# A change to a kernel

A Trainium2 kernel in raw Bass. Each change is traced through the code before it is run; then its result is given, and at the end why.

## The inputs

From the reference program:

~~~python
kernel_name = 'mk_perceiver_d1_seqx_r8_099cb9'
~~~

The reference program's inputs, by name, type and shape:

~~~text
x: float32 [8, 32, 512]
ctx_4096: float32 [8, 512, 512]
L0_xattn_Wq: float32 [1536, 512]
L0_xattn_Wk: float32 [384, 512]
L0_xattn_Wv: float32 [384, 512]
L0_xattn_Wo: float32 [512, 1536]
L0_attn_wq_a: float32 [192, 512]
L0_attn_q_norm_w: float32 [192]
L0_attn_wq_b: float32 [6144, 192]
L0_attn_wkv_a: float32 [128, 512]
L0_attn_kv_norm_w: float32 [64]
L0_attn_wkv_b: float32 [8192, 64]
L0_attn_wo: float32 [512, 4096]
L0_ffn_weight: float16 [512, 512]
L0_ffn_bias: float16 [1, 512]
~~~

## The kernel

This version passes the check below. Parts that the changes do not touch are left out, as marked.

~~~python
from contextlib import ExitStack
import numpy as np
import concourse.bass as bass
from concourse import mybir
ALU = mybir.AluOpType
ACT = mybir.ActivationFunctionType
AX = mybir.AxisListType
F32 = mybir.dt.float32
F32R = mybir.dt.float32r
F16 = mybir.dt.float16
P = 128
B, S, D = 8, 32, 512
TOK = B * S
TT = TOK // P
KC = D // P
CTX = 512
H, KV, HD = 16, 4, 96
G = H // KV
KVD = KV * HD
KEYS = CTX + S
HALF = KEYS // 2
NK = KVD // P
NV = CTX // P
NU = NK + NV
OT = H * HD // P
OG = OT // KV
XSCALE = 1.0 / float(np.sqrt(np.float32(HD)))
NH, NOPE, ROPE, VD = 32, 128, 64, 128
QL, KL = 192, 64
QB = QL - P
LAT = QL + KL + ROPE
MSCALE = 1.0 / float(np.sqrt(np.float32(NOPE + ROPE)))
LN_EPS, RMS_EPS = 1e-5, 1e-6
PAIRS = (B - 4) // 2
WARM = 5
B_PROJ, B_S, B_LAT, B_PAIR = 0, 2, 4, 6
B_TURN, B_OUT = 6, 7
NPAIR = NH // 2
RC = NH // 2 * ROPE
NQUAD = NH // 4
HP = NPAIR // 2
PARTNER = [i ^ 16 for i in range(32)]
def is_first(b):
    return isinstance(b, int) and b == 0
def left(b):
    return B - 1 - b if isinstance(b, int) else B
def each_batch(engine, step):
    step(0, 0)
    with engine.Fori(0, PAIRS) as i:
        for u in (1, 2):
            step(2 * i + u, u % 2)
    for b in range(2 * PAIRS + 1, B):
        step(b, b % 2)
def blocks_of(j):
    out, r = [], 0
    while r < P:
        head, at = divmod(P * j + r, HD)
        n = min(HD - at, P - r)
        out.append((r, head, at, n))
        r += n
    return out
def bits(halves):
    return halves.bitcast(F32)
def build(nc, A, out):
    with ExitStack() as ctx:
        def sb(name, shape, dt=F32, scope=ctx):
            return scope.enter_context(nc.sbuf_tensor(name, shape, dt))
        def sem(name):
            return ctx.enter_context(nc.semaphore(name))
        def overlay(region, nbytes, *groups):
            made = []
            for group in groups:
                with ExitStack() as scope:
                    made.append([sb(n, s, d, scope) for n, s, d in group])
            sb(region, [P, nbytes // 4])
            return made
        ps = ctx.enter_context(nc.psum_tensor("ps", [P, 8, 512], F32))
        xs = sb("xs", [P, TT, D])
# ... lines 79 to 87 left out
        bias = sb("bias", [P, D], F16)
# ... lines 89 to 95 left out
        (wq,), (kt1, v1, qc1, vlst, pt4), (wah, wal, was, mraw1, mraw2), (wo3, wf16, wf), (wc3,) = overlay(
            "r_wq", 32768,
            [("wq", [P, KC, H * HD], F32)],
            [("kt1", [HD, 2, KV, KEYS], F32R), ("v1", [P, NV + 1, KVD], F32), ("qc1", [HD, 2, H, S], F32R),
             ("vlst", [P, TT, KVD], F32), ("pt4", [P, P], F32)],
            [("wah", [P, NH, KL], F32R), ("wal", [P, NH, KL], F32R), ("was", [P, NH, KL], F32R),
# ... lines 102 to 104 left out
        (raw,), (woxr1,), (woxl1,), (qlah, qlal, qlbh, qlbl), (x3h, x3l) = overlay(
            "r_raw", 8192,
            [("raw", [P, KC, CTX], F32)], [("woxr1", [P, 4, D], F32)], [("woxl1", [P, 4, D], F32R)],
            [("qlah", [P, TOK], F32R), ("qlal", [P, TOK], F32R), ("qlbh", [P, TOK], F32R), ("qlbl", [P, TOK], F32R)],
            [("x3h", [P, KC, TOK], F32R), ("x3l", [P, KC, TOK], F32R)])
# ... lines 110 to 159 left out
        rope_scratch = nc.dram_tensor("rope_scratch", [2, 3, P, RC], F32, kind="Internal").ap()
        vlat = nc.dram_tensor("vlat_scratch", [TOK, KVD], F32, kind="Internal").ap()
        QPARTS = H * HD // 512
# ... lines 163 to 175 left out
        s_xn = sem("s_xn")
        s_xn_turned, s_xnT, s_xnT_low = sem("s_xn_turned"), sem("s_xnT"), sem("s_xnT_low")
# ... lines 178 to 183 left out
        s_k_high = sem("s_k_high")
        s_k_out, s_v_out = sem("s_k_out"), sem("s_v_out")
        s_keys = sem("s_keys")
        s_latent_keys = [sem(f"s_latent_keys{par}") for par in range(2)]
        s_latent_values = [sem(f"s_latent_values{par}") for par in range(2)]
        s_q_high, s_q_low = sem("s_q_high"), sem("s_q_low")
        s_scores, s_negmax, s_exps, s_probs, s_turned, s_probsT, s_probsT_lat, s_attended, s_attended_lat, s_placed = (
            sem(n) for n in ("s_scores", "s_negmax", "s_exps", "s_probs", "s_turned", "s_probsT", "s_probsT_lat",
                             "s_attended", "s_attended_lat", "s_placed"))
        s_wox_high, s_wox_low = sem("s_wox_high"), sem("s_wox_low")
        s_half_high, s_half_split, s_out_split = (
            sem(n) for n in ("s_half_high", "s_half_split", "s_out_split"))
        s_product = sem("s_product")
        s_residual = sem("s_residual")
        s_absorb_raw, s_absorb_out = sem("s_absorb_raw"), sem("s_absorb_out")
        s_absorbed, s_absorbed_high, s_absorbed_low = (
            sem(n) for n in ("s_absorbed", "s_absorbed_high", "s_absorbed_low"))
        s_rope_high, s_rope_low, s_rope_saved = sem("s_rope_high"), sem("s_rope_low"), sem("s_rope_saved")
        s_latents, s_squares, s_normed = sem("s_latents"), sem("s_squares"), sem("s_normed")
        s_latT, s_latT_high, s_latT_low = sem("s_latT"), sem("s_latT_high"), sem("s_latT_low")
        s_keyT, s_keyT_out, s_key_partner = sem("s_keyT"), sem("s_keyT_out"), sem("s_key_partner")
        s_queries, s_query_lat, s_rope_read = (
            sem(n) for n in ("s_queries", "s_query_lat", "s_rope_read"))
        s_mla_scores, s_mla_masked, s_mla_max, s_mla_shifted, s_mla_exps, s_mla_inverse, s_mla_probs, s_mla_probsT = (
            sem(n) for n in ("s_mla_scores", "s_mla_masked", "s_mla_max", "s_mla_shifted", "s_mla_exps",
                             "s_mla_inverse", "s_mla_probs", "s_mla_probsT"))
        s_weighted, s_weighted_high, s_weighted_low = (
            sem(n) for n in ("s_weighted", "s_weighted_high", "s_weighted_low"))
        s_combined, s_combined_high, s_combined_low = (
            sem(n) for n in ("s_combined", "s_combined_high", "s_combined_low"))
        s_wf_exact = sem("s_wf_exact")
        s_out = sem("s_out")
        mv = small[:, 0:4].rearrange("p (t c) -> p t c", t=TT)
        bns = small[:, 4:16].rearrange("p (t c) -> p t c", t=TT)
        va, sd, rr, nt = (small[:, 16 + 4 * i:20 + 4 * i] for i in range(4))
# ... lines 219 to 224 left out
        NPRO = NK + H * HD // P + TT
        QTILES = H * HD // P
        def cbank(p):
            if p < 6 or p == 8:
                return B_PAIR + p % 2
            return B_LAT + (p + (p > 8)) % 2
        def pbank(t):
            return B_PAIR + 1 - t
        def xbank(q):
            return 2 * (q % 2)
        def ybank(q):
            return 2 * (q % 2) + 1
        def of_batch(x, h, j):
            return x[:, HP * h:HP * h + HP, :].rearrange("p a (t j s) -> p j t a s", t=TT, j=4)[:, j]
        def kbank(b, par, j):
            return B_PROJ + (j if is_first(b) else (par + j) % 2)
        def sbank(g):
            return B_S + 2 * (g % 2)
        def latents_turned(g):
            return ps[:, sbank(g) + 1, HALF:HALF + P]
        def probs(g, first, last):
            return pr[:, S * g + first:S * g + last]
        def last_turned(i):
            return ps[:, (B_PROJ + 1, B_LAT)[i], 0:TOK].rearrange("p (k c) -> p k c", k=2)
        OPIECES = 1 + OG
        def vbank(b, par, i):
            return B_S + 1 if is_first(b) and i == 0 else B_PROJ + (par + NK + i) % 2
        KDMA, LKDMA = 16 * 6, 16 * 2
        @block.sync
        def _(sp):
            for k in range(KC):
                sp.dma_start(wst[:, 0, k, :], A["wkT"][:, k, :]).then_inc(s_wk[k], 16)
            sp.dma_start(wst[:, 1], A["wvT"]).then_inc(s_wv, 16)
            sp.dma_start(xs[:], A["x"].rearrange("(t p) d -> p t d", p=P)).then_inc(s_x, 16)
            for i in range(QPARTS):
                c = slice(512 * i, 512 * i + 512)
                sp.dma_start(wq[:, :, c], A["wqT"][:, :, c]).then_inc(s_wq[i], 16)
            def context(b):
                sp.wait_ge(s_ctx_low, KC * b)
                for k in range(KC):
                    sp.dma_start(raw[:, k, :], A["ctxT"][b][:, k, :]).then_inc(s_ctx[k], 16)
            def keys(b, par):
                for j in range(NK):
                    sp.wait_ge(s_k_out, NK * b + j + 1)
                    for r, g, at, n in blocks_of(j):
                        sp.dma_start(bits(kt[par][at:at + n, :, g, S:KEYS]),
                                     bits(kst[r:r + n, :, j, :])).then_inc(s_keys, 16)
            def latent_keys(b, par):
                for half in range(2):
                    sp.dma_start(bits(kt[par][:, half, :, 0:S]),
                                 bits(klat[:, half, :, bass.ds(S * b, S)])).then_inc(s_latent_keys[par], 16)
            def latent_values(b, par):
                for g in range(KV):
                    c = slice(HD * g, HD * g + HD)
                    sp.dma_start(vv[par][S * g:S * g + S, NV, c], vlat[bass.ds(S * b, S), c]
                                 ).then_inc(s_latent_values[par], 16)
# ... lines 281 to 301 left out
            def out_weights(n):
                sp.dma_start(woxr[n][:], A["woxT"][:, 4 * n:4 * n + 4, :]).then_inc(s_wox[n], 16)
            def rope_load(c):
                sp.dma_start(rope_raw[c][:], A["wqr"][c]).then_inc(s_rope_raw[c], 16)
            def rope_save(c):
                sp.wait_ge(s_rope_low, c + 1)
                sp.dma_start(rope_scratch[0, c], bits(rope_hi[c])).then_inc(s_rope_saved, 16)
                sp.dma_start(rope_scratch[1, c], bits(rope_lo[c][:])).then_inc(s_rope_saved, 16)
# ... lines 310 to 349 left out
            sp.wait_ge(s_rope_saved, 96)
            first, second = slice(0, NH // 2), slice(NH // 2, NH)
            for i, whole in enumerate((wrh, wrl)):
                for c, r in enumerate((first, second)):
                    sp.dma_start(bits(whole[:, r, :].rearrange("p h c -> p (h c)")), rope_scratch[i, c]
                                 ).then_inc(s_wr, 16)
            for i in range(2):
                for j, r in enumerate((first, second)):
                    sp.dma_start(bits(wrs[QB * i:QB * i + QB, r, :].rearrange("p h c -> p (h c)")),
                                 rope_scratch[i, 2, QB * j:QB * j + QB]).then_inc(s_wr, 16)
            sp.dma_start(wvn[:], A["wvn"]).then_inc(s_wvn, 16)
            sp.wait_ge(s_product, TT)
            sp.dma_start(wo0[:], A["wob"][:, 0:8, :]).then_inc(s_wo[0], 16)
            sp.dma_start(wo1[:], A["wob"][:, 8:16, :]).then_inc(s_wo[1], 16)
            sp.wait_ge(s_latents, TT)
            sp.dma_start(wo2[:], A["wob"][:, 16:24, :]).then_inc(s_wo[2], 16)
            sp.wait_ge(s_weighted, 1)
            sp.dma_start(wo3[:], A["wob"][:, 24:32, :]).then_inc(s_wo[3], 16)
            sp.dma_start(wf16[:], A["wfT"]).then_inc(s_wf, 16)
            for t in range(TT):
                sp.wait_ge(s_residual, 2 * TT + t + 1)
                sp.dma_start(out[P * t:P * t + P, :], xs[:, t, :]).then_inc(s_out, 16)
            sp.wait_ge(s_out, 16 * TT)
        @block.gpsimd
        def _(pool):
            def low(b, par, k):
                pool.wait_ge(s_ctx_high, KC * b + k + 1)
                pool.tensor_tensor(hl[par][:, k, :], raw[:, k, :], hh[par][:, k, :],
                                   ALU.subtract).then_inc(s_ctx_low, 1)
            def queries(b, par):
                pool.tensor_copy(qc[par][:, 0], qT[:, :, bass.ds(b * S, S)]).then_inc(s_q_high, 1)
            pool.memset(kpT[:], 0.0).then_inc(s_zeroed, 1)
            pool.memset(v0[:, NV, :], 0.0).then_inc(s_zeroed, 1)
            for k in range(KC):
                pool.wait_ge(s_wv_high, k + 1)
                pool.tensor_tensor(wvl[:, k, :], wst[:, 1, k, :], wvh[:, k, :], ALU.subtract).then_inc(s_wv_split, 1)
            for m in range(QTILES):
                c = slice(P * (m % 4), P * (m % 4) + P)
                pool.wait_ge(s_wq_high, m + 1)
                pool.tensor_tensor(hl1[:, :, c], wq[:, :, P * m:P * m + P], hh1[:, :, c],
                                   ALU.subtract).then_inc(s_wq_low, 1)
            pool.wait_ge(s_wq_low, QTILES)
            pool.memset(v1[:, NV, :], 0.0).then_inc(s_zeroed, 1)
            pool.wait_ge(s_q_high, 1)
            queries(1, 1)
            def ahead_of(b, par):
                if left(b) >= 2:
                    for k in range(KC):
                        low(b + 2, par, k)
                    pool.wait_ge(s_scores, KV * (b + 1))
                    queries(b + 2, par)
            def rope_low(c):
                pool.wait_ge(s_rope_high, c + 1)
                pool.tensor_tensor(rope_lo[c][:], rope_raw[c][:], rope_hi[c], ALU.subtract).then_inc(s_rope_low, 1)
            def wox_low(first, last):
                for i in range(first, last):
                    pool.wait_ge(s_wox_high, i + 1)
                    n, at = i // 4, i % 4
                    pool.tensor_tensor(woxl[n][:, at, :], woxr[n][:, at, :], woxh[n][:, at, :],
                                       ALU.subtract).then_inc(s_wox_low, 1)
            def half_low(i):
                c = slice(OT // 2 * i, OT // 2 * i + OT // 2)
                pool.wait_ge(s_half_high, i + 1)
                pool.tensor_tensor(ol[:, c, 0:P], outT[:, c, 0:P], oh[:, c, 0:P], ALU.subtract
                                   ).then_inc(s_half_split, 1)
            def beside(b, par):
                ahead_of(b, par)
                if is_first(b):
                    rope_low(0)
                    rope_low(1)
                if left(b) == 2:
                    rope_low(2)
# ... lines 422 to 426 left out
            def stat(tile):
                return tile.unsqueeze(2).to_broadcast([P, 16, 32])
            def shift(u):
                sc = pm[:, u, :].rearrange("p (a t) -> p a t", a=16)
                pool.wait_ge(s_mla_max, u + 1)
                pool.tensor_tensor(sc, sc, stat(mmx[u]), ALU.subtract).then_inc(s_mla_shifted, 1)
            def norm(u):
                sc = pm[:, u, :].rearrange("p (a t) -> p a t", a=16)
                pool.wait_ge(s_mla_inverse, u + 1)
                pool.tensor_tensor(sc, sc, stat(msum[u]), ALU.mult).then_inc(s_mla_probs, 1)
            shift(0)
            shift(1)
            norm(0)
            norm(1)
            shift(2)
            shift(3)
            norm(2)
            norm(3)
        @block.scalar
        def _(act):
            for k in range(KC):
                act.dma_start(raw[:, k, :], A["ctxT"][0][:, k, :]).then_inc(s_ctx[k], 16)
            for k in range(KC):
                act.wait_ge(s_ctx[k], 16)
                act.copy(hh0[:, k, :], raw[:, k, :]).then_inc(s_ctx_high, 1)
            act.dma_start(ident[:], A["ident"]).then_inc(s_const, 16)
            act.dma_start(ropek[:], A["ropek"]).then_inc(s_const, 16)
            act.dma_start(ropeq[:], A["ropeq"]).then_inc(s_const, 16)
            act.dma_start(cap[:], A["cap"]).then_inc(s_const, 16)
            act.dma_start(qnw[:], A["qnw"].partition_broadcast(P)).then_inc(s_const, 16)
            act.dma_start(kvnw[:], A["kvnw"].partition_broadcast(P)).then_inc(s_const, 16)
            act.dma_start(bias[:], A["bias"].partition_broadcast(P)).then_inc(s_const, 16)
            def root(n, lo, hi):
                act.wait_ge(s_var, n)
                act.activation(sd[:, lo:hi], va[:, lo:hi], ACT.Sqrt).then_inc(s_sd, 1)
            def rms_root(n, t):
                act.wait_ge(s_var, n)
                act.activation(sdb[:, 2 * t:2 * t + 2], vb[:, 2 * t:2 * t + 2], ACT.Sqrt).then_inc(s_sd, 1)
            def wox_high(first, last):
                for i in range(first, last):
                    n, at = i // 4, i % 4
                    if at == 0:
                        act.wait_ge(s_wox[n], 16)
                    if i == 4:
                        act.wait_ge(s_q_low, B)
                    if i == 8:
                        act.wait_ge(s_keys, KDMA * B)
                    act.copy(woxh[n][:, at, :], woxr[n][:, at, :]).then_inc(s_wox_high, 1)
            def half_high(i):
                if i == 0:
                    act.wait_ge(s_scores, KV * (B - 1))
                c = slice(OT // 2 * i, OT // 2 * i + OT // 2)
                act.copy(oh[:, c, 0:P], outT[:, c, 0:P]).then_inc(s_half_high, 1)
            def rope_high(c):
                act.wait_ge(s_rope_raw[c], 16)
                act.copy(rope_hi[c], rope_raw[c][:]).then_inc(s_rope_high, 1)
            def turn_out(n, bank, dst, first=0, last=TT):
                for t in range(first, last):
                    act.wait_ge(s_xn_turned, TT * n + t + 1)
                    act.copy(dst[:, :, P * t:P * t + P],
                             ps[:, bank + t, :].rearrange("p (k c) -> p k c", k=KC)).then_inc(s_xnT, 1)
            def v_out(b, par, i):
                n = NU * b + NK + i
                act.wait_ge(s_projected, n + 1)
                act.copy(vv[par][:, i, :], ps[:, vbank(b, par, i), 0:KVD]).then_inc(s_v_out, 1)
# ... lines 492 to 517 left out
            def k_high(b, par, j):
                if j == 0:
                    act.wait_ge(s_keys, KDMA * b)
                act.wait_ge(s_projected, NU * b + j + 1)
                act.copy(kst[:, 0, j, :], ps[:, kbank(b, par, j), :]).then_inc(s_k_high, 1)
            def exps(n, g):
                act.wait_ge(s_negmax, n + 1)
                act.activation(probs(g, 0, KEYS).rearrange("p (a k) -> p a k", a=2), ps[:, sbank(g):sbank(g) + 2, 0:HALF], ACT.Exp,
                               bias=nm[:, g:g + 1], accum_out=rs[:, g:g + 1]).then_inc(s_exps, 1)
            k_high(1, 1, 0)
            exps(0, 0)
# ... lines 529 to 565 left out
            def absorbed_high(m):
                bank = B_S if m % 2 == 0 else B_PAIR
                act.wait_ge(s_absorbed, m + 1)
                act.copy(wah[:, 8 * m:8 * m + 8, :],
                         ps[:, bank, :].rearrange("p (h c) -> p h c", h=8)).then_inc(s_absorbed_high, 1)
                act.copy(was[0:QB, 8 * m:8 * m + 8, :],
                         ps[0:QB, bank + 1, :].rearrange("p (h c) -> p h c", h=8)).then_inc(s_absorbed_high, 1)
            def latent_squares(t):
                act.wait_ge(s_latents, t + 1)
                act.activation(xn[:, t, 0:QL], ps[:, B_LAT + t, 0:QL], ACT.Square,
                               accum_out=ssq[:, 2 * t:2 * t + 1]).then_inc(s_squares, 1)
                act.activation(xn[:, t, QL:QL + KL], ps[:, B_LAT + t, QL:QL + KL], ACT.Square,
                               accum_out=ssq[:, 2 * t + 1:2 * t + 2]).then_inc(s_squares, 1)
            def absorb_out(m):
                act.wait_ge(s_absorb_raw, m + 1)
                bank = B_S if m % 2 == 0 else B_PAIR
                for i in range(2):
                    act.copy(mraw[m][:, 2 * i:2 * i + 2, :],
                             ps[:, bank + i, 0:2 * QL].rearrange("p (a q) -> p a q", a=2)).then_inc(s_absorb_out, 1)
# ... lines 585 to 603 left out
            def key_out():
                act.wait_ge(s_keyT, 1)
                act.copy(kpT[:, 0:2], ps[:, B_LAT, :].rearrange("p (a t) -> p a t", a=2)).then_inc(s_keyT_out, 1)
            def query_lat(q):
                act.wait_ge(s_queries, 2 * q + 2)
                act.copy(qlat[:, 2 * q:2 * q + 2, :],
                         ps[:, xbank(q), :].rearrange("p (i c) -> p i c", i=2)).then_inc(s_query_lat, 1)
            def latent_exps(w):
                act.wait_ge(s_mla_shifted, w + 1)
                act.activation(pm[:, w, :], pm[:, w, :], ACT.Exp, scale=MSCALE).then_inc(s_mla_exps, 1)
            def combined_high(p):
                act.wait_ge(s_combined, p + 1)
                act.copy(wc[p // 4][:, 2 * (p % 4), :], ps[:, cbank(p), :]).then_inc(s_combined_high, 1)
            def weighted_high(h):
                act.wait_ge(s_weighted, h + 1)
                for j in range(4):
                    act.copy(of_batch(och, h, j),
                             ps[:, j, :].rearrange("p (t a s) -> p t a s", t=TT, a=HP)).then_inc(s_weighted_high, 1)
            query_lat(0)
            absorbed_high(3)
            query_lat(1)
            key_out()
            query_lat(2)
            query_lat(3)
            combined_high(0)
            query_lat(4)
            combined_high(1)
            combined_high(2)
            combined_high(3)
            query_lat(5)
            latent_exps(0)
            query_lat(6)
            latent_exps(1)
            query_lat(7)
            combined_high(4)
            combined_high(5)
            weighted_high(0)
            combined_high(6)
            combined_high(7)
            combined_high(8)
            latent_exps(2)
            combined_high(9)
            latent_exps(3)
            for p in range(10, 13):
                combined_high(p)
            weighted_high(1)
            for p in range(13, NPAIR):
                combined_high(p)
            root(6, 0, 1)
            turn_out(2, B_PROJ, x3h, 0, 1)
            root(7, 1, 2)
            for i in range(2):
                act.wait_ge(s_xn_turned, 2 * TT + 2 + i)
                act.copy(x3h[:, 2 * i:2 * i + 2, P:TOK], last_turned(i)).then_inc(s_xnT, 1)
        @block.vector
        def _(dve):
            chain = [0, 0]
            def link(ins):
                chain[0] += 1
                ins.then_inc(s_link, 1)
                dve.wait_ge(s_link, chain[0] + chain[1])
            def inverse_root(n, lo, hi, cols=(va, sd, rr, nt)):
                va, sd, rr, nt = (c[:, lo:hi] for c in cols)
                dve.wait_ge(s_sd, n)
                link(dve.reciprocal(rr, sd))
                if hi - lo == 1:
                    link(dve.scalar_tensor_tensor(out=nt, in0=va, scalar=rr, in1=rr, op0=ALU.mult, op1=ALU.mult))
                else:
                    link(dve.tensor_tensor(nt, rr, rr, ALU.mult))
                    link(dve.tensor_tensor(nt, nt, va, ALU.mult))
                link(dve.tensor_scalar(nt, nt, -0.5, 1.5, ALU.mult, ALU.add))
                link(dve.tensor_tensor(rr, rr, nt, ALU.mult))
            def stats(t):
                link(dve.bn_stats(bns[:, t, :], xs[:, t, :]))
                link(dve.bn_aggr(mv[:, t, :], bns[:, t, :]))
            def normalise(n, lo, hi):
                dve.tensor_scalar(va[:, lo:hi], mv[:, lo:hi, 1], LN_EPS, None, ALU.add).then_inc(s_var, 1)
                inverse_root(n, lo, hi)
                for t in range(lo, hi):
                    dve.tensor_scalar(xn[:, t, :], xs[:, t, :], mv[:, t, 0:1], rr[:, t:t + 1],
                                      ALU.subtract, ALU.mult).then_inc(s_xn, 1)
            def high(b, par, k):
                dve.wait_ge(s_ctx[k], 16 * (b + 1))
                dve.tensor_copy(hh[par][:, k, :], raw[:, k, :]).then_inc(s_ctx_high, 1)
            def turn_low(n, bank, hi, lo, first=0, last=TT):
                for t in range(first, last):
                    c = slice(P * t, P * t + P)
                    dve.wait_ge(s_xnT, TT * n + t + 1)
                    dve.tensor_tensor(lo[:, :, c], ps[:, bank + t, :].rearrange("p (k c) -> p k c", k=KC), hi[:, :, c],
                                      ALU.subtract).then_inc(s_xnT_low, 1)
            def k_low(b, par, j):
                dve.wait_ge(s_k_high, NK * b + j + 1)
                dve.tensor_tensor(kst[:, 1, j, :], ps[:, kbank(b, par, j), :], kst[:, 0, j, :], ALU.subtract
                                  ).then_inc(s_k_out, 1)
# ... lines 698 to 704 left out
            def wv_high(k):
                dve.tensor_copy(wvh[:, k, :], wst[:, 1, k, :]).then_inc(s_wv_high, 1)
# ... lines 707 to 714 left out
            def wq_high(m):
                if m >= 4:
                    dve.wait_ge(s_lat_units, NK + m - 3)
                if m % 4 == 0:
                    dve.wait_ge(s_wq[m // 4], 16)
                c = slice(P * (m % 4), P * (m % 4) + P)
                dve.tensor_copy(hh1[:, :, c], wq[:, :, P * m:P * m + P]).then_inc(s_wq_high, 1)
# ... lines 722 to 737 left out
            def query_low(b, par):
                dve.wait_ge(s_q_high, b + 1)
                dve.tensor_tensor(qc[par][:, 1], qT[:, :, bass.ds(b * S, S)], qc[par][:, 0], ALU.subtract
                                  ).then_inc(s_q_low, 1)
            query_low(0, 0)
            query_low(1, 1)
            def o_out(b, first, last):
                n, c = last - first, bass.ds(S * b, S)
                o = ps[:, B_OUT, P * first:P * last].rearrange("p (g h s) -> p g h s", g=n, s=S)
                to = outT[:, OG * first:OG * last, c].rearrange("p (g h) s -> p g h s", g=n)
                dve.tensor_copy(to[0:HD], o[0:HD, :, 0:OG]).then_inc(s_placed, 1)
                for i in range(OG):
                    dve.tensor_copy(to[HD:P, :, i], o[32 * i:32 * i + 32, :, OG]).then_inc(s_placed, 1)
            def o_split(g):
                dve.wait_ge(s_placed, OPIECES * (B + g))
                c = slice(OG * g, OG * g + OG)
                link(dve.tensor_copy(oh[:, c, P:TOK], outT[:, c, P:TOK]))
                dve.tensor_tensor(ol[:, c, P:TOK], outT[:, c, P:TOK], oh[:, c, P:TOK], ALU.subtract
                                  ).then_inc(s_out_split, 1)
            def largest_negated(n, g):
                dve.wait_ge(s_scores, n + 1)
                dve.tensor_reduce(nm[:, g:g + 1], ps[:, sbank(g):sbank(g) + 2, 0:HALF], AX.XY, ALU.max, negate=True
                                  ).then_inc(s_negmax, 1)
            def scaled(n, g):
                dve.wait_ge(s_exps, n + 1)
                link(dve.reciprocal(ri[:, g:g + 1], rs[:, g:g + 1]))
                p = probs(g, 0, KEYS)
                dve.tensor_scalar(p, p, ri[:, g:g + 1], None, ALU.mult).then_inc(s_probs, 1)
            def residual(t):
                dve.wait_ge(s_product, t + 1)
                dve.tensor_tensor(xs[:, t, :], xs[:, t, :], ps[:, B_PROJ + t, :], ALU.add).then_inc(s_residual, 1)
                dve.wait_ge(s_residual, t + 1)
                stats(t)
            largest_negated(0, 0)
# ... lines 772 to 828 left out
            def absorbed_low(m):
                absorbed_low_first(m)
                absorbed_low_rest(m)
            def absorbed_low_first(m):
                bank, r = B_S if m % 2 == 0 else B_PAIR, slice(8 * m, 8 * m + 8)
                dve.wait_ge(s_absorbed_high, 2 * m + 1)
                dve.tensor_tensor(wal[:, r, :], ps[:, bank, :].rearrange("p (h c) -> p h c", h=8),
                                  wah[:, r, :], ALU.subtract).then_inc(s_absorbed_low, 1)
            def absorbed_low_rest(m):
                bank, r = B_S if m % 2 == 0 else B_PAIR, slice(8 * m, 8 * m + 8)
                dve.wait_ge(s_absorbed_high, 2 * m + 2)
                dve.tensor_tensor(was[QB:P, r, :], ps[0:QB, bank + 1, :].rearrange("p (h c) -> p h c", h=8),
                                  was[0:QB, r, :], ALU.subtract).then_inc(s_absorbed_low, 1)
            def rms(t):
                dve.wait_ge(s_squares, 2 * t + 2)
                link(dve.tensor_scalar(vb[:, 2 * t:2 * t + 1], ssq[:, 2 * t:2 * t + 1], 1.0 / QL, RMS_EPS,
                                       ALU.mult, ALU.add))
                dve.tensor_scalar(vb[:, 2 * t + 1:2 * t + 2], ssq[:, 2 * t + 1:2 * t + 2], 1.0 / KL, RMS_EPS,
                                  ALU.mult, ALU.add).then_inc(s_var, 1)
                inverse_root(4 + t, 2 * t, 2 * t + 2, (vb, sdb, rrb, ntb))
            def both(cols):
                return cols.unsqueeze(1).to_broadcast([P, 2, KL])
            for t in range(TT):
                rms(t)
                lat, scale = ps[:, B_LAT + t, :], rrb[:, 2 * t:2 * t + 1]
                dve.scalar_tensor_tensor(out=ql[:, t, 0:P], in0=lat[:, 0:P], scalar=scale, in1=qnw[:, 0:P],
                                         op0=ALU.mult, op1=ALU.mult).then_inc(s_normed, 1)
                dve.scalar_tensor_tensor(out=ql[:, t, P:P + 2 * QB].rearrange("p (d c) -> p d c", d=2),
                                         in0=both(lat[:, P:QL]), scalar=scale, in1=both(qnw[:, P:QL]),
                                         op0=ALU.mult, op1=ALU.mult).then_inc(s_normed, 1)
                if t == 0:
                    absorbed_low(0)
# ... lines 861 to 876 left out
            for t in range(TT):
# ... lines 878 to 880 left out
                dve.tensor_tensor(turned[:, 0], r[0], r[1], ALU.subtract).then_inc(s_normed, 1)
                dve.tensor_tensor(turned[:, 1], r[2], r[3], ALU.add).then_inc(s_normed, 1)
            def rope(q):
                dve.wait_ge(s_queries, 2 * q + 1)
                y = ps[:, ybank(q), :].rearrange("p (a s) -> p a s", s=S)
                cos, sin = (ropeq[:, i:i + 1, :].to_broadcast([P, 2 * B, S]) for i in range(2))
                dve.tensor_tensor(qpe[:, 2 * q:2 * q + 2, :].rearrange("p i (b s) -> p (i b) s", s=S), y, cos,
                                  ALU.mult).then_inc(s_rope_read, 1)
                dve.tensor_tensor(qsn[:, 2 * q:2 * q + 2, :].rearrange("p i (b s) -> p (i b) s", s=S), y, sin,
                                  ALU.mult).then_inc(s_rope_read, 1)
            def mask(u):
                dve.wait_ge(s_mla_scores, u // 2 + 1)
                dve.tensor_tensor(ptm[:, u, :].rearrange("p (a q) -> p a q", a=16),
                                  ps[:, B_LAT + u % 2, :].rearrange("p (a q) -> p a q", a=16),
                                  cap[:].unsqueeze(1).to_broadcast([P, 16, 32]), ALU.min).then_inc(s_mla_masked, 1)
            def largest(u):
                dve.wait_ge(s_mla_masked, u + 1)
                link(dve.transpose(pm[:, u, :], ptm[:, u, :]))
                dve.tensor_reduce(mmx[u], pm[:, u, :].rearrange("p (a t) -> p a t", a=16), AX.X, ALU.max
                                  ).then_inc(s_mla_max, 1)
            def total(u):
                dve.wait_ge(s_mla_exps, u + 1)
                link(dve.tensor_reduce(msum[u], pm[:, u, :].rearrange("p (a t) -> p a t", a=16), AX.X, ALU.add))
                dve.reciprocal(msum[u], msum[u]).then_inc(s_mla_inverse, 1)
            def back(u):
                dve.wait_ge(s_mla_probs, u + 1)
                dve.transpose(ptm[:, u, :], pm[:, u, :]).then_inc(s_mla_probsT, 1)
            def combined_low(p):
                dve.wait_ge(s_combined_high, p + 1)
                at = 2 * (p % 4)
                dve.tensor_tensor(wc[p // 4][:, at + 1, :], ps[:, cbank(p), :], wc[p // 4][:, at, :],
                                  ALU.subtract).then_inc(s_combined_low, 1)
            def weighted_low(h):
                for j in range(4):
                    dve.wait_ge(s_weighted_high, 4 * h + j + 1)
                    dve.tensor_tensor(of_batch(ocl, h, j), ps[:, j, :].rearrange("p (t a s) -> p t a s", t=TT, a=HP),
                                      of_batch(och, h, j), ALU.subtract).then_inc(s_weighted_low, 1)
# ... lines 918 to 961 left out
            dve.wait_ge(s_wf, 16)
            dve.tensor_copy(wf[:], wf16[:]).then_inc(s_wf_exact, 1)
            for t in range(TT):
                dve.wait_ge(s_product, TT + t + 1)
                dve.tensor_tensor(xs[:, t, :], xs[:, t, :], ps[:, pbank(t), :], ALU.add).then_inc(s_residual, 1)
                dve.wait_ge(s_residual, TT + t + 1)
                stats(t)
                dve.tensor_scalar(xn[:, t, :], xs[:, t, :], mv[:, t, 0:1], None, ALU.subtract).then_inc(s_xn, 1)
                dve.tensor_scalar(va[:, t:t + 1], mv[:, t:t + 1, 1], LN_EPS, None, ALU.add).then_inc(s_var, 1)
                if t == 0:
                    inverse_root(6, 0, 1)
                    turn_low(2, B_PROJ, x3h, x3l, 0, 1)
                    link(dve.tensor_tensor(xs[:, 0, :], xs[:, 0, :], bias[:], ALU.add))
            def finish(t):
                dve.wait_ge(s_product, 2 * TT + t + 1)
                dve.scalar_tensor_tensor(out=xs[:, t, :], in0=ps[:, B_S + t, :], scalar=rr[:, t:t + 1],
                                         in1=xs[:, t, :], op0=ALU.mult, op1=ALU.add).then_inc(s_residual, 1)
            finish(0)
            for i in range(2):
                c = slice(2 * i, 2 * i + 2)
                dve.wait_ge(s_xnT, 2 * TT + 2 + i)
                dve.tensor_tensor(x3l[:, c, P:TOK], last_turned(i), x3h[:, c, P:TOK], ALU.subtract).then_inc(s_xnT_low, 1)
            inverse_root(7, 1, 2)
            link(dve.tensor_tensor(xs[:, 1, :], xs[:, 1, :], bias[:], ALU.add))
            finish(1)
        @block.tensor
        def _(pe):
            def three(o, stationary, moving, first, last):
                (wh, wl), (mh, ml) = stationary, moving
                for i, (w, m) in enumerate(((wh, mh), (wl, mh), (wh, ml))):
                    mm = pe.matmul(o, w, m, start=first and i == 0, stop=last and i == 2)
                return mm
            def project(b, par, first, last):
                for step in range(first, last):
                    u, k = step // KC, step % KC
                    bank = kbank(b, par, u) if u < NK else vbank(b, par, u - NK)
                    if not is_first(b) and step < KC:
                        pe.wait_ge(s_ctx_low, KC * b + KC)
                    if is_first(b) and u == NK:
                        pe.wait_ge(s_wv_split, k + 1)
# ... lines 1002 to 1032 left out
            def turn(n, bank, first=0, last=TT):
                for t in range(first, last):
                    pe.wait_ge(s_xn, TT * n + t + 1)
                    for k in range(KC):
                        tr = pe.transpose(ps[:, bank + t, P * k:P * k + P], xn[:, t, P * k:P * k + P], ident[:])
                    tr.then_inc(s_xn_turned, 1)
# ... lines 1039 to 1045 left out
            project(0, 0, (NU - 1) * KC, NU * KC)
            pe.wait_ge(s_xnT_low, TT)
            for m in range(NPRO):
                if m >= 4:
# ... lines 1050 to 1083 left out
            def wox(t, first, last):
# ... lines 1085 to 1094 left out
                if last == OT:
                    mm.then_inc(s_product, 1)
            def attended(b, par, g):
                n, last = KV * b + g, left(b) == 0
# ... lines 1099 to 1115 left out
            def attended_lat(par, g):
                return pe.matmul(ps[0:HD, B_OUT, P * g:P * g + P], vv[par][:, NV, HD * g:HD * g + HD], pt4[:],
                                 start=False, stop=True, skip_group_check=True)
            def attended_lats(b, par):
                pe.wait_ge(s_probsT_lat, b + 1)
                pe.wait_ge(s_latent_values[par], 32 * (b + 2 - par))
                for g in range(KV):
                    mm = attended_lat(par, g)
                mm.then_inc(s_attended_lat, 1)
# ... lines 1125 to 1191 left out
            def absorb(m):
                bank = B_S if m % 2 == 0 else B_PAIR
                pe.wait_ge(s_absorb_out, 2 * m + 2)
                for i in range(4):
                    pe.transpose(ps[:, bank, P * i:P * i + P], mraw[m][:, i, 0:P], ident[:])
                    tr = pe.transpose(ps[0:QB, bank + 1, P * i:P * i + P], mraw[m][:, i, P:QL], ident[:])
                tr.then_inc(s_absorbed, 1)
            def latents(t):
                if t == 0:
                    pe.wait_ge(s_wa, 32)
                pe.wait_ge(s_xnT, TT + t + 1)
                for k in range(KC):
                    mm = pe.matmul(ps[:, B_LAT + t, 0:LAT], xnT[:, k, P * t:P * t + P], wa[k],
                                   start=(k == 0), stop=(k == KC - 1))
                mm.then_inc(s_latents, 1)
            def turn_queries(t):
                pe.wait_ge(s_normed, 2 * t + 2)
                pe.transpose(ps[:, B_PROJ, P * t:P * t + P], ql[:, t, 0:P], ident[:])
                tr = pe.transpose(ps[:, B_PROJ, TOK + P * t:TOK + P * t + P], ql[:, t, P:P + 2 * QB], ident[:])
                if t == TT - 1:
                    tr.then_inc(s_latT, 1)
            def turn_keys():
                pe.wait_ge(s_normed, 4 * TT)
                for t in range(TT):
                    pe.transpose(ps[:, B_LAT, P * t:P * t + P], kp[:, t, 0].rearrange("p d c -> p (d c)"), ident[:])
                    tr = pe.transpose(ps[:, B_LAT, TOK + P * t:TOK + P * t + P],
                                      kp[:, t, 1].rearrange("p d c -> p (d c)"), ident[:])
                tr.then_inc(s_keyT, 1)
            def block(w, heads):
                return w[:, heads, :].rearrange("p h c -> p (h c)")
            def queries(q):
                if q % 2 == 0:
                    pe.wait_ge(s_absorbed_low, 2 * (q // 2 + 1))
                if q == 1:
                    pe.wait_ge(s_absorbed_low, 6)
                if q >= 2:
                    pe.wait_ge(s_rope_read, 2 * (q - 1))
                    pe.wait_ge(s_query_lat, q - 1)
                for bank, (wh, wl, ws) in ((ybank(q), (wrh, wrl, wrs)), (xbank(q), (wah, wal, was))):
                    for i in range(2):
                        r = slice(4 * q + 2 * i, 4 * q + 2 * i + 2)
                        o = ps[:, bank, TOK * i:TOK * i + TOK]
                        three(o, (block(wh, r), block(wl, r)), (qlah[:], qlal[:]), True, False)
                        pe.matmul(o, block(ws, r), qlbh[:], start=False, stop=False)
                        mm = pe.matmul(o, block(ws, r), qlbl[:], start=False, stop=True)
                    mm.then_inc(s_queries, 1)
            def latent_scores(h):
                pe.wait_ge(s_query_lat, 4 * h + 4)
                pe.wait_ge(s_rope_read, 2 * (4 * h + 4))
                pe.wait_ge(s_key_partner, 1)
                if h == 1:
                    pe.wait_ge(s_mla_masked, 2)
                for t in range(TT):
                    for part, moving in enumerate((qlat, qpe, qsn)):
                        for j in range(4):
                            at = P * t + S * j
                            for odd in range(2):
                                r = slice(KL * odd, KL * odd + KL)
                                mm = pe.matmul(ps[S * j:S * j + S, B_LAT + odd, TOK * t:TOK * t + TOK],
                                               kpT[r, part, at:at + S], moving[r, HP * h:HP * h + HP, at:at + S],
                                               start=(part == 0), stop=(part == 2))
                mm.then_inc(s_mla_scores, 1)
            def combine(p):
                if 2 <= p < 6 or p > 10:
                    pe.wait_ge(s_combined_low, p - 1)
                if p == 8:
                    pe.wait_ge(s_combined_low, 5)
                if p in (9, 10):
                    pe.wait_ge(s_combined_low, p - 2)
                if p == 0:
                    pe.wait_ge(s_wvn, 16)
                    pe.wait_ge(s_absorbed_low, 8)
                if p == 6:
                    pe.wait_ge(s_mla_masked, 4)
                if p % 4 == 0:
                    pe.wait_ge(s_wo[p // 4], 16)
                for odd in range(2):
                    h = 2 * p + odd
                    mm = pe.matmul(ps[KL * odd:KL * odd + KL, cbank(p), :], wvn[:, h, :], wo[h // 8][:, h % 8, :],
                                   start=True, stop=True)
                mm.then_inc(s_combined, 1)
            def weighted(h):
                pe.wait_ge(s_mla_probsT, 2 * h + 2)
                if h == 0:
                    pe.wait_ge(s_query_lat, NQUAD)
                    pe.wait_ge(s_rope_read, 2 * NQUAD)
                else:
                    pe.wait_ge(s_weighted_low, 4)
                for t in range(TT):
                    for odd in range(2):
                        for j in range(4):
                            r = slice(S * j, S * j + S)
                            mm = pe.matmul(ps[KL * odd:KL * odd + KL, j, TOK * t:TOK * t + TOK], kp[r, t, 0, 0, :],
                                           ptm[r, 2 * h + odd, TOK * t:TOK * t + TOK], start=True, stop=True)
                mm.then_inc(s_weighted, 1)
            def product(h, t, first, last):
                c = slice(P * t, P * t + P)
                pe.wait_ge(s_weighted_low, 4 * h + 4)
                if h == 0 and first == 0:
                    pe.wait_ge(s_combined_low, 6 + 3 * t)
                for p in range(HP * h + first, HP * h + last):
                    pe.wait_ge(s_combined_low, p + 1)
                    w, at = wc[p // 4], 2 * (p % 4)
                    mm = three(ps[:, pbank(t), :], (och[:, p, c], ocl[:, p, c]), (w[:, at, :], w[:, at + 1, :]),
                               p == 0, p == NPAIR - 1)
                if HP * h + last == NPAIR:
                    mm.then_inc(s_product, 1)
            absorb_raw(0)
            absorb_raw(1)
# ... lines 1301 to 1304 left out
            latents(1)
            absorb_raw(2)
            absorb_raw(3)
            turn_queries(0)
            turn_queries(1)
            absorb(2)
            absorb(3)
            pe.wait_ge(s_wr, 16 * 8)
            pe.wait_ge(s_latT_high, 2)
            pe.wait_ge(s_latT_low, 2)
            queries(0)
            queries(1)
            turn_keys()
            queries(2)
            queries(3)
            combine(0)
            queries(4)
            combine(1)
            latent_scores(0)
            combine(2)
            combine(3)
            for q in range(5, NQUAD):
                queries(q)
            combine(4)
            latent_scores(1)
            combine(5)
            weighted(0)
            combine(6)
            combine(7)
            combine(8)
            product(0, 0, 0, 4)
            combine(9)
            combine(10)
            product(0, 0, 4, HP)
            combine(11)
            combine(12)
            product(0, 1, 0, 4)
            weighted(1)
            combine(13)
            combine(14)
            product(0, 1, 4, HP)
            combine(15)
            for t in range(TT):
                if t == 1:
# ... lines 1349 to 1353 left out
            pe.wait_ge(s_wf_exact, 1)
            def feed(t, half, k):
                return pe.matmul(ps[:, B_S + t, :], half[:, k, P * t:P * t + P], wf[:, k, :],
                                 start=(k == 0 and half is x3h), stop=(k == KC - 1 and half is x3l))
            pe.wait_ge(s_xnT, 2 * TT + 1)
            for k in range(KC):
                feed(0, x3h, k)
            pe.wait_ge(s_xnT_low, TT + 1)
            for k in range(KC):
                mm = feed(0, x3l, k)
            mm.then_inc(s_product, 1)
            pe.wait_ge(s_xn, 3 * TT)
            for k in range(KC):
                tr = pe.transpose(last_turned(k // 2)[:, k % 2], xn[:, 1, P * k:P * k + P], ident[:])
                if k % 2:
                    tr.then_inc(s_xn_turned, 1)
            for k in range(KC):
                if k % 2 == 0:
                    pe.wait_ge(s_xnT, 2 * TT + 2 + k // 2)
                feed(1, x3h, k)
            for k in range(KC):
                if k % 2 == 0:
                    pe.wait_ge(s_xnT_low, TT + 2 + k // 2)
                mm = feed(1, x3l, k)
            mm.then_inc(s_product, 1)
def lay_out(a):
    f = {k: np.ascontiguousarray(v) for k, v in a.items()}
    def chunks(w):
        return w.T.reshape(KC, P, w.shape[0]).transpose(1, 0, 2)
    def packed(w):
        w = np.concatenate([w[:, :OG], w[:, OG].reshape(KV, OG, HD // OG, D)], 2)
        return w.reshape(OT, P, D).transpose(1, 0, 2)
    turn = np.concatenate([np.arange(0, ROPE, 2), np.arange(1, ROPE, 2)])
    kva = f["L0_attn_wkv_a"]
    wqb = f["L0_attn_wq_b"].reshape(NH, NOPE + ROPE, QL)
    wkvb = f["L0_attn_wkv_b"].reshape(NH, NOPE + VD, KL)
    swap = np.arange(ROPE).reshape(2, 16, 2).transpose(0, 2, 1).reshape(-1)
    wqr = wqb[:, NOPE:, :][:, swap, :].transpose(2, 0, 1)
    freq = (1.0 / 10000.0 ** (np.arange(0, ROPE, 2, dtype=np.float32) / np.float32(ROPE))).astype(np.float32)
    ang = np.outer(np.arange(S, dtype=np.float32), freq).astype(np.float32)
    cos, sin = np.cos(ang).astype(np.float32), np.sin(ang).astype(np.float32)
    freqs = np.tile(swap // 2, 2)
    sign = np.tile(np.where(swap % 2, -1.0, 1.0), 2).astype(np.float32)
    ropeq = np.stack([cos.T[freqs], sin.T[freqs] * sign[:, None]], 1)
    big = np.finfo(np.float32)
    cap = np.where(np.triu(np.ones((S, S), bool)), big.max, big.min).astype(np.float32)
    d = {
        "x": f["x"].reshape(TOK, D),
        "ctxT": f["ctx_4096"].transpose(0, 2, 1).reshape(B, KC, P, CTX).transpose(0, 2, 1, 3),
        "wkT": chunks(f["L0_xattn_Wk"]), "wvT": chunks(f["L0_xattn_Wv"]), "wqT": chunks(f["L0_xattn_Wq"]),
        "woxT": packed(f["L0_xattn_Wo"].T.reshape(KV, G, HD, D)),
        "waT": chunks(np.concatenate([f["L0_attn_wq_a"], kva[:KL], kva[KL:][turn]])),
        "wqbn": wqb[:, :NOPE, :].transpose(1, 0, 2),
        "wqr": np.stack([wqr[:P, :NH // 2].reshape(P, RC), wqr[:P, NH // 2:].reshape(P, RC),
                         np.concatenate([wqr[P:, :NH // 2].reshape(QB, RC), wqr[P:, NH // 2:].reshape(QB, RC)])]),
        "wkn": wkvb[:, :NOPE, :].transpose(1, 0, 2),
        "wvn": wkvb[:, NOPE:, :].transpose(1, 0, 2),
        "wob": f["L0_attn_wo"].T.reshape(NH, VD, D).transpose(1, 0, 2),
        "wfT": chunks(f["L0_ffn_weight"]),
        "bias": f["L0_ffn_bias"].reshape(D), "qnw": f["L0_attn_q_norm_w"], "kvnw": f["L0_attn_kv_norm_w"],
        "ident": np.eye(P, dtype=np.float32),
        "ropek": np.tile(np.stack([cos, sin], 1), (4, 1, 1)), "ropeq": ropeq, "cap": np.tile(cap, (4, 1)),
    }
    return {k: np.ascontiguousarray(v) for k, v in d.items()}
def kernel(**inputs):
    from concourse import bacc
    from concourse.bass_utils import run_bass_kernel_spmd
    nc = bacc.Bacc("TRN2", target_bir_lowering=False, num_devices=1)
    arrays = lay_out({k: np.asarray(v) for k, v in inputs.items()})
    aps = {k: nc.dram_tensor("in_" + k, v.shape, mybir.dt.from_np(v.dtype), kind="ExternalInput").ap()
           for k, v in arrays.items()}
    out = nc.dram_tensor("out_0", (TOK, D), F32, kind="ExternalOutput").ap()
    build(nc, aps, out)
    r = run_bass_kernel_spmd(nc, [{"in_" + k: v for k, v in arrays.items()}], core_ids=[0])
    return r.results[0]["out_0"].reshape(B, S, D)
~~~

## The check

Each version is built for the chip and then run in the instruction-level simulator with its race detector on. The run must end, and the outputs must be finite and agree with the reference within bounds. A version can fail by a data race, a semaphore race, a deadlock, NaN or inf, wrong values, a read of memory that it has not written, or a refusal by the build. The simulator fills memory that was never written with NaN and refuses most reads of bytes that still belong to an earlier tile.

## Change 1, to the kernel above

~~~diff
--- before.py
+++ after.py
@@ -196,6 +196,10 @@
         s_product = sem("s_product")
         s_residual = sem("s_residual")
         s_absorb_raw, s_absorb_out = sem("s_absorb_raw"), sem("s_absorb_out")
+        s_biased = sem("s_biased")
+        sides = (slice(0, D // 2), slice(D // 2, D))
+        def side_bank(side):
+            return B_S + 1 if side.start == 0 else B_LAT + 1
         s_absorbed, s_absorbed_high, s_absorbed_low = (
             sem(n) for n in ("s_absorbed", "s_absorbed_high", "s_absorbed_low"))
         s_rope_high, s_rope_low, s_rope_saved = sem("s_rope_high"), sem("s_rope_low"), sem("s_rope_saved")
@@ -366,10 +370,11 @@
             sp.wait_ge(s_weighted, 1)
             sp.dma_start(wo3[:], A["wob"][:, 24:32, :]).then_inc(s_wo[3], 16)
             sp.dma_start(wf16[:], A["wfT"]).then_inc(s_wf, 16)
-            for t in range(TT):
-                sp.wait_ge(s_residual, 2 * TT + t + 1)
-                sp.dma_start(out[P * t:P * t + P, :], xs[:, t, :]).then_inc(s_out, 16)
-            sp.wait_ge(s_out, 16 * TT)
+            sp.wait_ge(s_residual, 2 * TT + 1)
+            sp.dma_start(out[0:P, :], xs[:, 0, :]).then_inc(s_out, 16)
+            sp.wait_ge(s_residual, 2 * TT + 3)
+            sp.dma_start(out[P:TOK, sides[1]], xs[:, 1, sides[1]]).then_inc(s_out, 16)
+            sp.wait_ge(s_out, 16 * 3)
         @block.gpsimd
         def _(pool):
             def low(b, par, k):
@@ -442,6 +447,8 @@
             shift(3)
             norm(2)
             norm(3)
+            pool.wait_ge(s_xn, 3 * TT)
+            pool.tensor_tensor(xs[:, 1, :], xs[:, 1, :], bias[:], ALU.add).then_inc(s_biased, 1)
         @block.scalar
         def _(act):
             for k in range(KC):
@@ -625,8 +632,8 @@
             key_out()
             query_lat(2)
             query_lat(3)
+            query_lat(4)
             combined_high(0)
-            query_lat(4)
             combined_high(1)
             combined_high(2)
             combined_high(3)
@@ -655,6 +662,8 @@
             for i in range(2):
                 act.wait_ge(s_xn_turned, 2 * TT + 2 + i)
                 act.copy(x3h[:, 2 * i:2 * i + 2, P:TOK], last_turned(i)).then_inc(s_xnT, 1)
+            act.wait_ge(s_residual, 2 * TT + 2)
+            act.dma_start(out[P:TOK, sides[0]], xs[:, 1, sides[0]]).then_inc(s_out, 16)
         @block.vector
         def _(dve):
             chain = [0, 0]
@@ -982,8 +991,11 @@
                 dve.wait_ge(s_xnT, 2 * TT + 2 + i)
                 dve.tensor_tensor(x3l[:, c, P:TOK], last_turned(i), x3h[:, c, P:TOK], ALU.subtract).then_inc(s_xnT_low, 1)
             inverse_root(7, 1, 2)
-            link(dve.tensor_tensor(xs[:, 1, :], xs[:, 1, :], bias[:], ALU.add))
-            finish(1)
+            dve.wait_ge(s_biased, 1)
+            for i in range(2):
+                dve.wait_ge(s_product, 2 * TT + 2 + i)
+                dve.scalar_tensor_tensor(out=xs[:, 1, sides[i]], in0=ps[:, side_bank(sides[i]), sides[i]], scalar=rr[:, 1:2],
+                                         in1=xs[:, 1, sides[i]], op0=ALU.mult, op1=ALU.add).then_inc(s_residual, 1)
         @block.tensor
         def _(pe):
             def three(o, stationary, moving, first, last):
@@ -1261,8 +1273,8 @@
                 if p == 0:
                     pe.wait_ge(s_wvn, 16)
                     pe.wait_ge(s_absorbed_low, 8)
-                if p == 6:
-                    pe.wait_ge(s_mla_masked, 4)
+                if p in (6, 7):
+                    pe.wait_ge(s_mla_masked, p - 3)
                 if p % 4 == 0:
                     pe.wait_ge(s_wo[p // 4], 16)
                 for odd in range(2):
@@ -1317,8 +1329,8 @@
             turn_keys()
             queries(2)
             queries(3)
+            queries(4)
             combine(0)
-            queries(4)
             combine(1)
             latent_scores(0)
             combine(2)
@@ -1326,8 +1338,8 @@
             for q in range(5, NQUAD):
                 queries(q)
             combine(4)
+            combine(5)
             latent_scores(1)
-            combine(5)
             weighted(0)
             combine(6)
             combine(7)
@@ -1367,15 +1379,21 @@
                 tr = pe.transpose(last_turned(k // 2)[:, k % 2], xn[:, 1, P * k:P * k + P], ident[:])
                 if k % 2:
                     tr.then_inc(s_xn_turned, 1)
+            def feed_side(half, k, side):
+                return pe.matmul(ps[:, side_bank(side), side], half[:, k, P:TOK], wf[:, k, side],
+                                 start=(k == 0 and half is x3h), stop=(k == KC - 1 and half is x3l))
             for k in range(KC):
                 if k % 2 == 0:
                     pe.wait_ge(s_xnT, 2 * TT + 2 + k // 2)
-                feed(1, x3h, k)
+                feed_side(x3h, k, sides[0])
             for k in range(KC):
-                if k % 2 == 0:
-                    pe.wait_ge(s_xnT_low, TT + 2 + k // 2)
-                mm = feed(1, x3l, k)
-            mm.then_inc(s_product, 1)
+                feed_side(x3h, k, sides[1])
+            for side in sides:
+                for k in range(KC):
+                    if k % 2 == 0:
+                        pe.wait_ge(s_xnT_low, TT + 2 + k // 2)
+                    mm = feed_side(x3l, k, side)
+                mm.then_inc(s_product, 1)
 def lay_out(a):
     f = {k: np.ascontiguousarray(v) for k, v in a.items()}
     def chunks(w):
~~~

### Trace

1. The diff, hunk by hunk.
 - Names: `s_biased`, `sides` (columns 0:256 and 256:512), `side_bank` (bank B_S+1 = 3, bank B_LAT+1 = 5).
 - Sync: output tile 0 is sent at `s_residual` 5, tile 1's right half at 7, and the last wait is `s_out` 48.
 - Pool: after `norm(3)`, waits `s_xn` 6, adds `bias` to `xs[:, 1, :]`, increments `s_biased`.
 - Scalar: `query_lat(4)` moves ahead of `combined_high(0)`; at the end, a DMA of tile 1's left half at `s_residual` 6.
 - Vector: the bias link and `finish(1)` become a wait on `s_biased` and two half-width ops at `s_product` 6 and 7.
 - `combine`: p=6 waits `s_mla_masked` 3, p=7 waits 4.
 - Tensor order: `queries(4)` before `combine(0)`; `combine(5)` before `latent_scores(1)`.
 - Tensor tail: `feed(1, ...)` becomes `feed_side` into banks 3 and 5, with two `s_product` increments.

2. Tail counts, with TT=2. `residual(t)` gives `s_residual` 1 and 2, the second residual loop gives 3 and 4, `finish(0)` gives 5, and the halves give 6 and 7. Sync at 5 therefore follows tile 0, Scalar at 6 follows the left half, and Sync at 7 follows the right half. All these increments come from one in-order engine. `s_product` stands at 4 after both attention products, 5 after `feed(0)`, then 6 and 7; the Vector waits `2 * TT + 2 + i` are 6 and 7. The counts match.

3. `s_out` gets three increments of 16 from two queues. Could the wait pass early? 48 is the full sum, so no subset meets it. The Trainium skill's DMA page warns about intermediate values of a shared semaphore; only the total is awaited here. The destinations are `out[0:P, :]`, `out[P:TOK, 0:256]` and `out[P:TOK, 256:512]`: all 256 rows, disjoint. Scalar's DMA reads columns 0:256 while Vector writes 256:512, so those bytes are disjoint too.

4. Pool's bias add: does it race with Vector's use of `xs[:, 1, :]`? Vector writes it in the residual add (waited by `s_residual`), reads it in `stats(1)`, then in `dve.tensor_scalar(xn[:, t, :], xs[:, t, :], ...).then_inc(s_xn, 1)`. The counts fit the passing tensor wait `s_xn` 3*TT: t=1 of this loop gives the sixth increment. It fires on completion, so the last read is over. Afterwards Vector does not touch `xs[:, 1, :]` until `dve.wait_ge(s_biased, 1)`. The write-back is covered from both ends.

5. Has `bias` landed for Pool? Its DMA increments `s_const`, and Pool prints no wait for it here. Vector reads `bias` for tile 0 at t=0, before the t=1 `s_xn` increment, so the constant wait that Vector stands behind, in lines left out, carries to Pool through `s_xn`. Operands are fp32 and fp16 SBUF with fp32 output, no PSUM: the elementwise path computes in fp32, and nothing printed makes the mix illegal. Pool's `norm(3)` is ahead of it and does not depend on the tail, so no cycle arises.

6. Half ops on Vector. `rr[:, 1:2]` comes from `inverse_root(7, 1, 2)`, whose last op is a `link`, hence waited. `in0` is the only PSUM tensor. Removing one `link` leaves the dynamic `chain` count consistent, since each remaining link counts itself.

7. Banks 3 and 5 in the tail. Is bank 5 free? `cbank` gives bank 5 for p = 7, 10, 12, 14; the last is p=14, read by `combined_high(14)` and `combined_low(14)`. `product` executes `pe.wait_ge(s_combined_low, p + 1)` up to 16, and the tail comes later in the tensor stream; `combined_low(14)` itself follows `combined_high(14)` by semaphore. Bank 5 is free. Bank 3 was the old target of `feed(1)`, and its `weighted(1)` reads end before the `s_weighted_low` 8 wait. The transposes use banks 1 and 4 (`last_turned`), `finish(0)` reads bank 2.

8. Accumulation. Left: x3h k=0 starts bank 3, and x3l k=3 stops it. Right: the same in bank 5. Separate banks mean neither start clears the other's bits, which is the rule the Trainium skill's PSUM page gives for a zero region. While Vector reads bank 3 at `s_product` 6, the tensor engine writes only bank 5. The right-hand x3h run follows the left one's waits, and x3l waits `s_xnT_low` 4 and 5 as before. Each group has 8 matmuls on 256 columns.

9. `combine` waits. `mask(u)` reads bank `B_LAT + u % 2`: u=2 reads bank 4, u=3 bank 5. `cbank(6)` is 4, `cbank(7)` is 4 + 7%2 = 5. `s_mla_masked` 3 means masks 0, 1, 2 are done, so bank 4 is free; 4 frees bank 5. The narrowed wait at p=6 is exact because p=7 now waits by itself.

10. `queries(4)` early. It waits `s_absorbed_low` 6 (heads 16-19 belong to m=2, right), `s_rope_read` 6, and `s_query_lat` 3. It writes banks 0 and 1, last used by `queries(2)`, whose readers are `rope(2)` and `query_lat(2)`. Scalar reaches `query_lat(2)` before `query_lat(4)`, and `query_lat(4)` needs `s_queries` 10, issued before `combine(0)`: both engines moved together. A cycle would need Vector to run `combined_low(0)` before `rope(2)`; Vector's calling order is in lines left out. `combine(0)` keeps its own `s_absorbed_low` 8 for bank 6.

11. `combine(5)` before `latent_scores(1)`. It waits `s_combined_low` 4, so `combined_low(3)` must not stand behind `mask(2)` on Vector. Scalar runs `combined_high(3)` before `query_lat(5)`, and `latent_scores(1)` needs `s_query_lat` 8, so the data is available early; Vector's order is left out. Bank 7 was last used by p=3, covered. `combined_high(5)` may now write `wc[1]` slot 2 while `latent_scores(1)` runs; `combined_high(4)` already writes that same tile's slot 0 with no wait for those scores. The placement of `wc[1]` is left out, so an overlap with a score operand cannot be read off and is not assumed.

12. Weighing. No printed line gives a race, miscount or illegal operand. Remaining risk is a cycle through Vector's unprinted order (steps 10, 11). The riskiest new access is Pool's in-place write of `xs[:, 1, :]`, closed by `pool.wait_ge(s_xn, 3 * TT)` and `dve.wait_ge(s_biased, 1)`. The forecast is a pass.

Verdict before the run: it passes the check (chance of passing: 85 in 100).

### Result

The version passed the check. It also gave the right result on a Trainium2 chip.

## Why change 1 passed

A near version failed with a data race:

~~~text
PsumBankConflict: PSUM bank conflict (core 0): DVE READ(ps) and the earlier PE WRITE(ps) both use PSUM bank 3, partitions 0-31, and nothing orders them: the earlier instruction is PE instruction #1988 and engine DVE is only synchronized with PE instructions through #1984.
Prior Instruction I-4149 :  PE Matmult out=[dt.float32@ps_set+1792:[[4096, 128], [1, 256]]] in=[dt.float32r@wf_set+1792:[[2048, 128], [1, 256]], dt.float32r@x3l_set+896:[[1024, 128], [1, 128]]] start_tensor_calc=False stop_tensor_calc=True tile_size=(128, 128) tile_position=(0, 0)  update:S[s_product]++1
[cut]
~~~

From that version to this one:

~~~diff
--- before.py
+++ after.py
@@ -199,4 +199,6 @@
         s_biased = sem("s_biased")
         sides = (slice(0, D // 2), slice(D // 2, D))
+        def side_bank(side):
+            return B_S + 1 if side.start == 0 else B_LAT + 1
         s_absorbed, s_absorbed_high, s_absorbed_low = (
             sem(n) for n in ("s_absorbed", "s_absorbed_high", "s_absorbed_low"))
@@ -993,5 +995,5 @@
             for i in range(2):
                 dve.wait_ge(s_product, 2 * TT + 2 + i)
-                dve.scalar_tensor_tensor(out=xs[:, 1, sides[i]], in0=ps[:, B_S + 1, sides[i]], scalar=rr[:, 1:2],
+                dve.scalar_tensor_tensor(out=xs[:, 1, sides[i]], in0=ps[:, side_bank(sides[i]), sides[i]], scalar=rr[:, 1:2],
                                          in1=xs[:, 1, sides[i]], op0=ALU.mult, op1=ALU.add).then_inc(s_residual, 1)
         @block.tensor
@@ -1379,7 +1381,6 @@
                     tr.then_inc(s_xn_turned, 1)
             def feed_side(half, k, side):
-                return pe.matmul(ps[:, B_S + 1, side], half[:, k, P:TOK], wf[:, k, side],
-                                 start=(k == 0 and half is x3h and side is sides[0]),
-                                 stop=(k == KC - 1 and half is x3l), skip_group_check=True)
+                return pe.matmul(ps[:, side_bank(side), side], half[:, k, P:TOK], wf[:, k, side],
+                                 start=(k == 0 and half is x3h), stop=(k == KC - 1 and half is x3l))
             for k in range(KC):
                 if k % 2 == 0:
~~~

The place most easily broken is the overlap of the two halves of tile 1. The left half's last matmul raises `s_product` to 6. Vector then reads that half from PSUM while the tensor engine still issues four `x3l` matmuls for the right half. `side_bank` keeps this legal: the left half is in bank 3 and the right half in bank 5, in the reader and in `feed_side` alike.

The near version put both halves in `B_S + 1`. Its message names PE instruction #1988, the matmul with output offset 1792, that is bank 3, columns 256 to 511. It also says that DVE was synchronized only through #1984, four instructions earlier. That fits the left half's last matmul and then the four of the right half. The columns were disjoint, but the bank was shared.

The deciding rule is from the message and the Trainium skill's PSUM page: two engines must be ordered per bank and quadrant, not per address. In the kernel before the change, `finish(1)` waited for the only increment after all of `feed(1, ...)`, so no write remained.

Bank 5 is free by then: its last user is p=14, and `product` waits for `s_combined_low` up to 16. With separate banks each half also takes its own `start`.

The trace in hindsight. The forecast was right. Step 8 decided it, by separating the Vector read of bank 3 from the tensor writes to bank 5; step 7 supported it by showing bank 5 free. Step 12 ranked Pool's in-place add as riskiest, whereas the near version's failure lay in the bank sharing.

Steps 10 and 11 left Vector's order open because those lines are left out. The pass shows no deadlock, and the chip run also ended with the right result. Step 5 rested on an unseen constant wait and on the mixed fp32 and fp16 add; the build and both runs accepted it. Step 11's doubt about `wc[1]` produced no reported race.

To carry over. When one PSUM result is split so that a reader starts on the first part while matmuls still write the second, check that the parts lie in different banks (or quadrants) and that the new bank's last reader is already waited for; disjoint columns are not enough.
